# Graph attention layer, then gated edge convolution with normalised node outputs

A Trainium2 kernel in raw Bass, and a series of changes to it. Each change is traced through the code, then its result is given.

Edges are scattered into `NG` = 88 groups of 256 slots in DRAM, each group belonging to one block of 128 nodes. A first sweep loads each group, gathers the `dst` rows, and adds attention-weighted sums from PSUM into `acc`; a node loop of five passes, two blocks each, then divides, normalises and writes the table `tab_d`. A second sweep gathers from that table and runs skewed on the tensor, scalar and vector engines: the early part of a group precedes the late part of the group before it, and bank 3 of `ps` serves both as `psI` and as the output of `last`. A final loop of five passes adds `x1`, normalises and stores the result. Semaphores counted per group or per pass order the hand-overs between engines inside these sweeps and loops, and most between dependent instructions of one engine.

## The inputs

The reference program's inputs, by name, type and shape:

~~~text
x: float32 [1250, 512]
src: int32 [20000]
dst: int32 [20000]
edge_attr_32: float32 [20000, 32]
edge_attr_4: float32 [20000, 4]
L0_gnn_W: float32 [512, 512]
L0_gnn_b: float32 [512]
L0_gnn_a: float32 [1024, 1]
L1_gnn_W_pre0: float32 [128, 128]
L1_gnn_b_pre0: float32 [128]
L1_gnn_W_pre1: float32 [128, 128]
L1_gnn_W_nd0: float32 [128, 128]
L1_gnn_b_nd0: float32 [128]
L1_gnn_W_nd1: float32 [128, 128]
L1_gnn_W_g1: float32 [256, 256]
L1_gnn_b_g1: float32 [256]
L1_gnn_W_g2: float32 [256, 256]
L1_gnn_b_g2: float32 [256]
L1_gnn_W_f1: float32 [32, 32]
L1_gnn_W_f2: float32 [32, 512]
L1_gnn_W_s1: float32 [384, 32]
L1_gnn_W_s2: float32 [32, 512]
L1_gnn_W_o0: float32 [128, 128]
L1_gnn_b_o0: float32 [128]
L1_gnn_W_o1: float32 [128, 128]
~~~

## The kernel

This version passes the check below. Parts that the changes do not touch are left out, as marked.

~~~python
import numpy as np
import concourse.bass as bass
from concourse import mybir
from contextlib import ExitStack
F32 = mybir.dt.float32
F32R = mybir.dt.float32r
I32 = mybir.dt.int32
BF16 = mybir.dt.bfloat16
ALU = mybir.AluOpType
ACT = mybir.ActivationFunctionType
AX = mybir.AxisListType
N, D, E = 1250, 512, 20000
MUL, HID, EA, SH = 128, 32, 32, 4
P = 128
NB = -(-N // P)
NPAD = NB * P
LASTN = N - (NB - 1) * P
EP = 125
EC = E // EP
GE = 2 * P
NG = (E + NB * (GE - 1)) // GE
NT = 2 * NG
assert NG % 4 == 0
ROW = EA + SH + 2
IL, JD = EA + SH, EA + SH + 1
XT = D + 2
TC, ONE = D, D + 1
TW = D + 3 * MUL
R = 4
SLOPE = 0.1
EPS = 1e-5
NS = 4
def build(nc, x, src, dst, edge_rows, W, b, a, W_pre0, b_pre0, W_pre1, W_nd0, b_nd0, W_nd1, W_g1, b_g1,
          W_g2, b_g2, W_f1, W_f2, W_s1, W_s2, W_o0, b_o0, W_o1, out):
    ctx = ExitStack()
    with ctx:
        def sb(name, shape, dt=F32, scope=ctx):
            return scope.enter_context(nc.sbuf_tensor(name, shape, dt))
        def sem(name):
            return ctx.enter_context(nc.semaphore(name))
        slots_d = nc.dram_tensor("slots_d", [P * NT, ROW], F32, kind="Internal").ap()
        xt_d = nc.dram_tensor("xt_d", [NPAD, XT], F32, kind="Internal").ap()
        tab_d = nc.dram_tensor("tab_d", [NPAD, TW], F32, kind="Internal").ap()
# ... lines 44 to 119 left out
        ps = ctx.enter_context(nc.psum_tensor("ps", [P, 8, 512], F32))
# ... lines 121 to 137 left out
        vn = [0]
        def link(eng, ins):
            vn[0] += 1
            ins.then_inc(vc, 1)
            eng.wait_ge(vc, vn[0])
        with nc.Block() as block:
            loads = [0]
            @block.sync
            def _(sp):
# ... lines 147 to 154 left out
                for c in range(NT // 22):
                    sp.dma_start(sd[:, 22 * c:22 * c + 22, :], fill[:, :, :]).then_inc(filled, 16)
                sp.wait_ge(filled, 16 * (NT // 22))
                sp.wait_ge(xt_ready, 1)
                sp.dma_start(xt_d.rearrange("(b p) n -> p b n", p=P), xt[:, :, :]).then_inc(xt_out, 16)
# ... lines 160 to 162 left out
                def load(dst_, src_):
                    loads[0] += 1
                    act.dma_start(dst_, src_).then_inc(in_w, 16)
# ... lines 166 to 188 left out
            NLOADS = 28
# ... lines 190 to 308 left out
        with nc.Block() as block:
            @block.vector
            def _(v):
                def batch(c, h, guard):
                    if guard is not None:
                        v.wait_ge(scattered[h], guard)
                    v.tensor_scalar(stage[:, h, :, :].bitcast(I32), er[:, bass.ds(c, NS), :].bitcast(I32), 0, None, ALU.bitwise_or)
                    v.tensor_copy(stage_pos[:, h, :], rowpos[:, bass.ds(c, NS)]).then_inc(staged, 1)
                batch(0, 0, None)
                batch(NS, 1, None)
                with v.Fori(1, EC // (2 * NS)) as i:
                    for h in range(2):
                        batch(i * (2 * NS) + h * NS, h, i * (16 * NS))
            @block.gpsimd
            def _(g):
                with g.Fori(0, EC // (2 * NS)) as i:
                    for h in range(2):
                        g.wait_ge(staged, i * 2 + (h + 1))
                        g.sem_inc(issue, 1)
                        for k in range(NS):
                            g.indirect_dma_start(slots_d[:, :], bass.IndirectOffsetOnAxis(ap=stage_pos[:, h, k:k + 1], axis=0),
                                                 stage[:, h, k, :], None).then_inc(scattered[h], 16)
                for h in range(2):
                    g.wait_ge(scattered[h], 16 * NS * (EC // (2 * NS)))
# ... lines 333 to 339 left out
        ev = sb("ev", [P, R, 2], scope=sweep1)
        aw = sb("aw", [P, R, 2, P], scope=sweep1)
        ed_in = [sem(f"ed_in{r}") for r in range(R)]
        xg_in = [sem(f"xg_in{r}") for r in range(R)]
        s_done = sem("s_done")
        z_done = sem("z_done")
        zl_done = sem("zl_done")
        e_done = sem("e_done")
        a_done = sem("a_done")
        row_done = sem("row_done")
        acc_done = sem("acc_done")
        issue1 = sem("issue1")
        def turn(eng, body):
            for g in range(R):
                body(g, g, 1)
            with eng.Fori(0, (NG - R) // R) as j:
                for c in range(R):
                    body(j * R + (R + c), c, j + 2)
        def skewed(eng, early, late, after=None):
            for g in range(R):
                early(g, g, 1)
                if g:
                    late(g - 1, g - 1, 1)
                if after:
                    after(g, g, 1)
            with eng.Fori(0, (NG - R) // R) as j:
                for c in range(R):
                    early(j * R + (R + c), c, j + 2)
                    late(j * R + (R + c - 1), (c - 1) % R, j + (2 if c else 1))
                    if after:
                        after(j * R + (R + c), c, j + 2)
            late(NG - 1, R - 1, NG // R)
        def first(g, m):
            return isinstance(g, int) and g < m
        with nc.Block() as block:
            @block.sync
            def _(sp):
                def load(g, r, n):
                    if not first(g, R):
                        sp.wait_ge(a_done, g - (R - 1))
                    sp.dma_start(ed[:, r, :, :], sd2[:, bass.ds(g * 2, 2), :]).then_inc(ed_in[r], 16)
                turn(sp, load)
            @block.gpsimd
            def _(gp):
                def gather(g, r, n):
                    if not first(g, R):
                        gp.wait_ge(row_done, g - (R - 1))
                        gp.sem_inc(issue1, 1)
                    gp.wait_ge(ed_in[r], n * 16)
                    gp.sem_inc(issue1, 1)
                    for k in range(2):
                        gp.indirect_dma_start(xg[:, r, k, :], None, xt_d[:, :],
                                              bass.IndirectOffsetOnAxis(ap=ed[:, r, k, JD:JD + 1].bitcast(I32), axis=0))\
                          .then_inc(xg_in[r], 16)
                turn(gp, gather)
            @block.vector
            def _(v):
                def early(g, r, n):
                    blk_r = v.value_load(gblk[0:1, bass.ds(g, 1)], min_val=0, max_val=NB - 1)
                    v.wait_ge(ed_in[r], n * 16)
                    for k in range(2):
                        ins = v.scalar_tensor_tensor(junk2[:, k, :], iota[:, :], ed[:, r, k, IL:IL + 1],
                                                     s_bc[:, bass.ds(blk_r, 1), :].rearrange("p b n -> p (b n)"),
                                                     ALU.is_equal, ALU.mult, accum_out=sv[:, r, k:k + 1])
                    ins.then_inc(s_done, 1)
                    v.wait_ge(s_done, g + 1)
                    v.wait_ge(xg_in[r], n * 32)
                    v.tensor_tensor(z[:, r, :], sv[:, r, :], xg[:, r, :, TC], ALU.add).then_inc(z_done, 1)
                    v.wait_ge(z_done, g + 1)
                    v.scalar_tensor_tensor(zl[:, r, :], z[:, r, :], SLOPE, z[:, r, :], ALU.mult, ALU.max).then_inc(zl_done, 1)
                def late(g, r, n):
                    v.wait_ge(e_done, g + 1)
                    for k in range(2):
                        ins = v.tensor_scalar(aw[:, r, k, :], iota[:, :], ed[:, r, k, IL:IL + 1], ev[:, r, k:k + 1],
                                              ALU.is_equal, ALU.mult)
                    ins.then_inc(a_done, 1)
                def later(g, r):
                    blk_r = v.value_load(gblk[0:1, bass.ds(g, 1)], min_val=0, max_val=NB - 1)
                    v.wait_ge(row_done, g + 1)
                    u = r % 2
                    if not first(g, 1):
                        v.wait_ge(acc_done, g)
                    dst_ = acc[:, bass.ds(blk_r, 1), :].rearrange("p b n -> p (b n)")
                    v.tensor_tensor(dst_, dst_, ps[:, 2 * u:2 * u + 2, :].rearrange("p b n -> p (b n)")[:, 0:D + 1],
                                    ALU.add).then_inc(acc_done, 1)
                def late_all(g, r, n):
                    late(g, r, n)
                    if not first(g, 1):
                        later(g - 1, (r - 1) % R)
# ... lines 429 to 431 left out
            def _(act):
                def body(g, r, n):
                    act.wait_ge(zl_done, g + 1)
                    act.activation(ev[:, r, :], zl[:, r, :], ACT.Exp).then_inc(e_done, 1)
                turn(act, body)
            @block.tensor
            def _(pe):
                def body(g, r, n):
                    u = r % 2
                    pe.wait_ge(a_done, g + 1)
                    if not first(g, 2):
                        pe.wait_ge(acc_done, g - 1)
                    for k in range(2):
                        pe.matmul(ps[:, 2 * u, :], aw[:, r, k, :], xg[:, r, k, 0:D], start=(k == 0), stop=(k == 1))
                        mm = pe.matmul(ps[:, 2 * u + 1, 0:1], aw[:, r, k, :], xg[:, r, k, ONE:ONE + 1],
                                       start=(k == 0), stop=(k == 1))
                    mm.then_inc(row_done, 1)
                turn(pe, body)
# ... lines 450 to 453 left out
        yT = sb("yT", [P, 2, D], scope=nodes)
        hb = sb("hb", [P, 2, D], scope=nodes)
        stats = sb("stats", [P, 2, 6], scope=nodes)
        mv = sb("mv", [P, 2, 2], scope=nodes)
        sd_ = sb("sd_", [P, 2], scope=nodes)
        rstd = sb("rstd", [P, 2], scope=nodes)
        x1c = sb("x1c", [P, 2, D], scope=nodes)
        xT = sb("xT", [P, 4, GE], scope=nodes)
        sq = sb("sq", [P, 3, GE], scope=nodes)
        n1T = sb("n1T", [P, GE], scope=nodes)
        p0T = sb("p0T", [P, GE], scope=nodes)
        uT = sb("uT", [P, 2, GE], scope=nodes)
        eT = sb("eT", [P, 2, GE], scope=nodes)
        hT = sb("hT", [P, 2, GE], scope=nodes)
        gT = sb("gT", [P, 2, GE], scope=nodes)
        xgT = sb("xgT", [P, 3, GE], scope=nodes)
        tabrow = sb("tabrow", [P, 2, TW], scope=nodes)
        issue3 = sem("issue3")
        q_v = sem("q_v")
        q_a = sem("q_a")
        q_p = sem("q_p")
        tab_out = sem("tab_out")
        VN, AN, PN = 20, 9, 8
        def pair_psum(k0, n):
            return ps[:, k0:k0 + n, :]
        with nc.Block() as block:
            @block.vector
            def _(v):
                link(v, v.tensor_tensor(xt[:, :, 0:D], xt[:, :, 0:D], b_bc[:, :].unsqueeze(1).to_broadcast([P, NB, D]), ALU.add))
                with v.Fori(0, NB // 2) as q:
                    vb = q * VN
                    step = [0]
                    def done(ins):
                        step[0] += 1
                        ins.then_inc(q_v, 1)
                    def own():
                        v.wait_ge(q_v, vb + step[0])
                    two = bass.ds(q * 2, 2)
                    done(v.tensor_scalar(rcp[:, :], acc[:, two, D], 1.0, None, ALU.mult))
                    own()
                    done(v.reciprocal(rcp[:, :], rcp[:, :]))
                    own()
                    v.tensor_scalar(ya[:, 0, :], acc[:, bass.ds(q * 2, 1), 0:D].rearrange("p b n -> p (b n)"), rcp[:, 0:1], None, ALU.mult)
                    done(v.tensor_scalar(ya[:, 1, :], acc[:, bass.ds(q * 2 + 1, 1), 0:D].rearrange("p b n -> p (b n)"), rcp[:, 1:2], None, ALU.mult))
                    v.wait_ge(q_p, q * PN + 2)
                    done(v.tensor_tensor(hb[:, :, :], xt[:, two, 0:D], pair_psum(2, 2), ALU.add))
                    own()
                    for k in range(2):
                        ins = v.bn_stats(stats[:, k, :], hb[:, k, :])
                    done(ins)
                    own()
# ... lines 505 to 507 left out
                    done(ins)
                    v.wait_ge(q_a, q * AN + 2)
                    done(v.reciprocal(rstd[:, :], sd_[:, :]))
                    own()
# ... lines 512 to 515 left out
                    done(v.tensor_scalar(x1[:, two, :], x1c[:, :, :], 1.0, None, ALU.mult))
                    v.wait_ge(q_a, q * AN + 3)
                    done(v.tensor_tensor(sq[:, :, :], xT[:, 1:4, :], xT[:, 1:4, :], ALU.mult))
                    own()
                    done(v.tensor_tensor(sq[:, 0, :], sq[:, 0, :], sq[:, 1, :], ALU.add))
                    own()
                    done(v.tensor_tensor(sq[:, 0, :], sq[:, 0, :], sq[:, 2, :], ALU.add))
                    v.wait_ge(q_p, q * PN + 4)
                    for k in range(2):
                        v.tensor_copy(tabrow[:, k, D:TW], ps[:, 6 + k, 0:3 * MUL])
                    done(v.tensor_scalar(p1h[:, two, :], ps[:, 6:8, 0:3 * MUL], 1.0, None, ALU.mult))
                    own()
                    done(v.tensor_tensor(p1l[:, two, :], ps[:, 6:8, 0:3 * MUL], p1h[:, two, :].bitcast(F32), ALU.subtract))
                    v.wait_ge(q_a, q * AN + 7)
                    done(v.tensor_scalar(eT[:, :, :], eT[:, :, :], 1.0, None, ALU.add))
                    own()
                    done(v.reciprocal(eT[:, :, :], eT[:, :, :]))
                    own()
                    done(v.tensor_tensor(hT[:, :, :], uT[:, :, :], eT[:, :, :], ALU.mult))
                    v.wait_ge(q_a, q * AN + 9)
                    done(v.tensor_tensor(xgT[:, :, :], xT[:, 1:4, :], gT[:, 1, :].unsqueeze(1).to_broadcast([P, 3, GE]), ALU.mult))
                    v.wait_ge(q_p, q * PN + 8)
                    v.tensor_copy(tabrow[:, :, P:D], ps[:, 0:2, P:D])
                    done(v.tensor_tensor(tabrow[:, :, 0:P], ps[:, 0:2, 0:P], bnd_bc[:, :].unsqueeze(1).to_broadcast([P, 2, P]), ALU.add))
# ... lines 540 to 544 left out
            def _(act):
                with act.Fori(0, NB // 2) as q:
                    step = [0]
                    def done(ins):
                        step[0] += 1
                        ins.then_inc(q_a, 1)
                    act.wait_ge(q_p, q * PN + 1)
                    done(act.activation(yT[:, :, :], pair_psum(0, 2), ACT.Copy))
                    act.wait_ge(q_v, q * VN + 6)
                    done(act.activation(sd_[:, :], mv[:, :, 1], ACT.Sqrt, bias=epsc[:, 0:1]))
                    act.wait_ge(q_p, q * PN + 3)
                    done(act.activation(xT[:, :, :], pair_psum(0, 2), ACT.Copy))
                    act.wait_ge(q_v, q * VN + 12)
                    done(act.activation(n1T[:, :], sq[:, 0, :], ACT.Sqrt, scale=1.0 / 3.0))
                    act.wait_ge(q_p, q * PN + 4)
                    done(act.activation(p0T[:, :], ps[:, 2, 0:GE], ACT.Identity, bias=bpre[:, 0:1]))
                    act.wait_ge(q_p, q * PN + 5)
                    for h in range(2):
                        ins = act.activation(uT[:, h, :], ps[:, 3, GE * h:GE * h + GE], ACT.Identity, bias=bg1[:, h:h + 1])
                    done(ins)
                    act.wait_ge(q_a, q * AN + 6)
                    done(act.activation(eT[:, :, :], uT[:, :, :], ACT.Exp, scale=-1.0))
                    act.wait_ge(q_p, q * PN + 6)
                    done(act.activation(P0[:, bass.ds(q * 2, 2), :], ps[:, 2, GE:512].rearrange("p (k n) -> p k n", k=2), ACT.Copy))
                    act.wait_ge(q_p, q * PN + 7)
                    for h in range(2):
                        ins = act.activation(gT[:, h, :], ps[:, 4, GE * h:GE * h + GE], ACT.Identity, bias=bg2[:, h:h + 1])
# ... lines 572 to 575 left out
            def _(pe):
                with pe.Fori(0, NB // 2) as q:
                    pe.wait_ge(q_v, q * VN + 3)
                    for k in range(2):
                        for c in range(4):
                            mm = pe.transpose(ps[:, k, P * c:P * c + P], ya[:, k, P * c:P * c + P], ident[:, :])
                    mm.then_inc(q_p, 1)
                    pe.wait_ge(q_a, q * AN + 1)
                    for k in range(2):
                        for c in range(4):
                            mm = pe.matmul(ps[:, 2 + k, :], yT[:, k, P * c:P * c + P], W_sb[:, c, :], start=(c == 0), stop=(c == 3))
                    mm.then_inc(q_p, 1)
                    pe.wait_ge(q_v, q * VN + 8)
                    for c in range(4):
                        for k in range(2):
                            s_ = x1c[:, k, 0:P] if c == 0 else x1c[:, k, P + c - 1:D:3]
                            mm = pe.transpose(ps[:, c // 2, GE * (c % 2) + P * k:GE * (c % 2) + P * k + P], s_, ident[:, :])
                    mm.then_inc(q_p, 1)
                    pe.wait_ge(q_a, q * AN + 3)
                    pe.matmul(ps[:, 2, 0:GE], wpre0[:, :], xT[:, 0, :], start=True, stop=True)
                    for k in range(2):
                        for c in range(3):
                            mm = pe.matmul(ps[:, 6 + k, P * c:P * c + P], xT[:, 1 + c, P * k:P * k + P], wpre1[:, :], start=True, stop=True)
                    mm.then_inc(q_p, 1)
                    pe.wait_ge(q_a, q * AN + 4)
                    for h in range(2):
                        pe.matmul(ps[:, 3, GE * h:GE * h + GE], wg1[:, 0, P * h:P * h + P], xT[:, 0, :], start=True, stop=False)
                        mm = pe.matmul(ps[:, 3, GE * h:GE * h + GE], wg1[:, 1, P * h:P * h + P], n1T[:, :], start=False, stop=True)
                    mm.then_inc(q_p, 1)
                    pe.wait_ge(q_a, q * AN + 5)
                    for k in range(2):
                        mm = pe.matmul(ps[:, 2, GE + P * k:GE + P * k + P], p0T[:, P * k:P * k + P],
                                       ws1ab[:, :, :].rearrange("p q h -> p (q h)"), start=True, stop=True)
                    mm.then_inc(q_p, 1)
                    pe.wait_ge(q_v, q * VN + 17)
                    for h in range(2):
                        for c in range(2):
                            mm = pe.matmul(ps[:, 4, GE * h:GE * h + GE], wg2[:, c, P * h:P * h + P], hT[:, c, :], start=(c == 0), stop=(c == 1))
                    mm.then_inc(q_p, 1)
                    pe.wait_ge(q_v, q * VN + 18)
                    for k in range(2):
                        pe.matmul(ps[:, k, 0:P], gT[:, 0, P * k:P * k + P], wnd0[:, :], start=True, stop=True)
# ... lines 618 to 621 left out
            def _(sp):
                with sp.Fori(0, NB // 2) as q:
                    sp.wait_ge(q_v, q * VN + 19)
                    sp.dma_start(tab_d[bass.ds(q * GE, GE), :].rearrange("(k p) w -> p k w", p=P), tabrow[:, :, :]).then_inc(tab_out, 16)
                sp.wait_ge(tab_out, 16 * (NB // 2))
            @block.gpsimd
            def _(gp):
                gp.wait_ge(tab_out, 16 * (NB // 2))
                gp.memset(acc[:, :, :], 0.0)
# ... lines 631 to 649 left out
        cc = sb("cc", [P, 2, 3 * P], scope=sweep2)
        msg = W_sb[:, :, :].rearrange("p (u k) n -> p u k n", u=2)
        ed2 = [sem(f"ed2_{r}") for r in range(R)]
        xj_in = [sem(f"xj_in{r}") for r in range(R)]
# ... lines 654 to 659 left out
        prod_ready = sem("prod_ready")
        ip_ready = sem("ip_ready")
        ipT_ready = sem("ipT_ready")
        hid_ready = sem("hid_ready")
        abs_done = sem("abs_done")
        exp_done = sem("exp_done")
        ln_done = sem("ln_done")
        sp_done = sem("sp_done")
        sph_done = sem("sph_done")
        comb_ready = sem("comb_ready")
        s_ready = sem("s_ready")
        s_copied = sem("s_copied")
        f_ready = sem("f_ready")
        w_done = sem("w_done")
        lv = sem("lv")
        msg_ready = sem("msg_ready")
        sum_ready = sem("sum_ready")
        acc2_done = sem("acc2_done")
        LV = 4
        psT, psI, psH, psS = ps[:, 2, :], ps[:, 3, :], ps[:, 4, :], ps[:, 5, :]
        with nc.Block() as block:
            @block.sync
            def _(sp):
                def load(g, r, n):
                    if not first(g, R):
                        sp.wait_ge(msg_ready, g - (R - 1))
                    sp.dma_start(ed[:, r, :, :], sd2[:, bass.ds(g * 2, 2), :]).then_inc(ed2[r], 16)
                turn(sp, load)
            @block.gpsimd
            def _(gp):
                def gather(g, r, n):
                    gp.wait_ge(ed2[r], n * 16)
                    gp.sem_inc(issue2, 1)
                    for k in range(2):
                        gp.indirect_dma_start(xj[:, r, k, :], None, tab_d[:, :],
                                              bass.IndirectOffsetOnAxis(ap=ed[:, r, k, JD:JD + 1].bitcast(I32), axis=0))\
                          .then_inc(xj_in[r], 16)
                turn(gp, gather)
            @block.tensor
            def _(pe):
                def early(g, r, n):
                    blk_r = pe.value_load(gblk[0:1, bass.ds(g, 1)], min_val=0, max_val=NB - 1)
                    pe.wait_ge(oh_ready, g + 1)
                    if not first(g, 1):
                        pe.wait_ge(eaT_ready, g)
                    for k in range(2):
                        pe.transpose(psT[:, P * k:P * k + P], oh[:, r, k, :], ident[:, :])
                    for k in range(2):
                        mm = pe.transpose(psT[0:EA, GE + P * k:GE + P * k + P], ed[:, r, k, 0:EA], ident[:, :])
                    mm.then_inc(tr_ready, 1)
                    pe.wait_ge(ohT_ready, g + 1)
                    if not first(g, 1):
                        pe.wait_ge(prod_ready, g)
                    for k in range(2):
                        for part, tab in enumerate((p1h, p1l)):
                            mm = pe.matmul(ps[:, k, 0:3 * MUL], ohT[:, r, P * k:P * k + P],
                                           tab[:, bass.ds(blk_r, 1), :].rearrange("p b n -> p (b n)"),
                                           start=(part == 0), stop=(part == 1))
                    mm.then_inc(pi_ready, 1)
                    pe.wait_ge(prod_ready, g + 1)
                    if not first(g, 1):
                        pe.wait_ge(ipT_ready, g)
                    for k in range(2):
                        for c in range(3):
                            mm = pe.matmul(psI[:, P * k:P * k + P], prod[:, k, P * c:P * c + P], ident[:, :],
                                           start=(c == 0), stop=(c == 2))
                    mm.then_inc(ip_ready, 1)
                    pe.wait_ge(eaT_ready, g + 1)
                    pe.wait_ge(ipT_ready, g + 1)
                    if not first(g, 1):
                        pe.wait_ge(sp_done, g)
                    pe.matmul(psH[:, 0:GE], ws1c[:, :, :].rearrange("p q h -> p (q h)"), ipT[:, :], start=True, stop=False)
                    pe.matmul(psH[:, 0:GE], P0c[:, r, :], ohT[:, r, :].bitcast(F32), start=False, stop=True)
                    pe.matmul(psH[:, GE:512], wf1r[:, :, :].rearrange("p q h -> p (q h)"), eaT[:, r, :],
                              start=True, stop=True).then_inc(hid_ready, 1)
                def late(g, r, n):
                    u = r % 2
                    pe.wait_ge(comb_ready, g + 1)
                    for k in range(2):
                        if not (k == 0 and first(g, 1)):
                            pe.wait_ge(s_copied, g * 2 + k)
                        pe.matmul(psS, hcomb[:, u, P * k:P * k + P], wstack[:, 0, :], start=True, stop=True).then_inc(s_ready, 1)
                        if k == 0 and not first(g, 1):
                            pe.wait_ge(w_done, g)
                        mm = pe.matmul(ps[:, 6 + k, :], hcomb[:, u, GE + P * k:GE + P * k + P], wstack[:, 1, :], start=True, stop=True)
                    mm.then_inc(f_ready, 1)
                def last(g, r):
                    u = r % 2
                    pe.wait_ge(msg_ready, g + 1)
                    if not first(g, 1):
                        pe.wait_ge(acc2_done, g)
                    for k in range(2):
                        mm = pe.matmul(ps[:, 3, :], oh[:, r, k, :], msg[:, u, k, :], start=(k == 0), stop=(k == 1))
                    mm.then_inc(sum_ready, 1)
                def tail(g, r, n):
                    late(g, r, n)
                    if not first(g, 1):
                        last(g - 1, (r - 1) % R)
                def head(g, r, n):
                    if not first(g, 3):
                        pe.wait_ge(acc2_done, g - 2)
                    early(g, r, n)
                skewed(pe, head, tail)
                last(NG - 1, R - 1)
            @block.scalar
            def _(act):
                def early(g, r, n):
                    blk_r = act.value_load(gblk[0:1, bass.ds(g, 1)], min_val=0, max_val=NB - 1)
                    act.activation(P0c[:, r, :], P0[:, bass.ds(blk_r, 1), :].rearrange("p b n -> p (b n)"), ACT.Copy)
                    act.wait_ge(tr_ready, g + 1)
                    act.activation(ohT[:, r, :], psT[:, 0:GE], ACT.Copy).then_inc(ohT_ready, 1)
                    act.activation(eaT[:, r, :], psT[0:EA, GE:512], ACT.Copy).then_inc(eaT_ready, 1)
                    act.wait_ge(ip_ready, g + 1)
                    act.activation(ipT[:, :], psI[:, 0:GE], ACT.Copy).then_inc(ipT_ready, 1)
                    act.wait_ge(hid_ready, g + 1)
                    act.activation(absx[:, :], psH, ACT.Abs).then_inc(abs_done, 1)
                    act.wait_ge(abs_done, g + 1)
                    act.activation(expx[:, :], absx[:, :], ACT.Exp, scale=-1.0).then_inc(exp_done, 1)
                    act.wait_ge(exp_done, g + 1)
                    if not first(g, 1):
                        act.wait_ge(sp_done, g)
                    act.activation(lnx[:, :], expx[:, :], ACT.Ln, scale=0.5, bias=half[:, 0:1]).then_inc(ln_done, 1)
                    act.wait_ge(sp_done, g + 1)
                    if not first(g, 1):
                        act.wait_ge(comb_ready, g)
                    act.activation(sph[:, :], sp_[:, :], ACT.Copy).then_inc(sph_done, 1)
                def late(g, r, n):
                    for k in range(2):
                        act.wait_ge(s_ready, g * 2 + (k + 1))
                        if k == 0 and not first(g, 1):
                            act.wait_ge(w_done, g)
                        act.activation(S_sb[:, k, :], psS, ACT.Copy).then_inc(s_copied, 1)
                skewed(act, early, late)
            @block.vector
            def _(v):
                def sh(r, k, m):
                    return ed[:, r, k, EA + m:EA + m + 1]
                def early(g, r, n):
                    v.wait_ge(ed2[r], n * 16)
                    if not first(g, R):
                        v.wait_ge(sum_ready, g - (R - 1))
                    for k in range(2):
                        ins = v.tensor_scalar(oh[:, r, k, :], iota[:, :], ed[:, r, k, IL:IL + 1], None, ALU.is_equal)
                    ins.then_inc(oh_ready, 1)
                    v.wait_ge(xj_in[r], n * 32)
                    v.wait_ge(pi_ready, g + 1)
                    if not first(g, 1):
                        v.wait_ge(ip_ready, g)
                    v.tensor_tensor(prod[:, :, :], ps[:, 0:2, 0:3 * MUL], xj[:, r, :, D:TW], ALU.mult).then_inc(prod_ready, 1)
                    v.wait_ge(ln_done, g + 1)
                    v.scalar_tensor_tensor(sp_[:, :], psH, 0.0, lnx[:, :], ALU.max, ALU.add).then_inc(sp_done, 1)
                def split(g, r, n):
                    u = r % 2
                    v.wait_ge(sph_done, g + 1)
                    if not first(g, 2):
                        v.wait_ge(f_ready, g - 1)
                    v.scalar_tensor_tensor(hcomb[:, u, :], sph[:, :].bitcast(F32), odd32[:, 0:1], sp_[:, :],
                                           ALU.mult, ALU.subtract).then_inc(comb_ready, 1)
                def late(g, r, n):
                    u = r % 2
                    v.wait_ge(f_ready, g + 1)
                    v.wait_ge(s_copied, g * 2 + 2)
                    v.tensor_tensor(wv[:, :, :], S_sb[:, :, :], ps[:, 6:8, :], ALU.mult).then_inc(w_done, 1)
                    if not first(g, 2):
                        v.wait_ge(sum_ready, g - 1)
                    v.wait_ge(w_done, g + 1)
                    lb = g * LV
                    for k in range(2):
                        v.tensor_scalar(dd[:, 0, k, :], xj[:, r, k, P:2 * P], sh(r, k, 1), None, ALU.mult)
                        v.scalar_tensor_tensor(t1[:, k, :], xj[:, r, k, 0:P], sh(r, k, 0), wv[:, k, 0:P], ALU.mult, ALU.mult)
                        v.scalar_tensor_tensor(cc[:, k, :].rearrange("p (m n) -> p m n", m=3),
                                               xj[:, r, k, P:D].rearrange("p (m n) -> p m n", m=3), sh(r, k, 0),
                                               wv[:, k, 2 * P:3 * P].unsqueeze(1).to_broadcast([P, 3, P]), ALU.mult, ALU.mult)
                    v.tensor_tensor(bb[:, :, :], wv[:, :, P:2 * P], xj[:, r, :, 0:P], ALU.mult).then_inc(lv, 1)
                    v.wait_ge(lv, lb + 1)
                    for k in range(2):
                        ins = v.scalar_tensor_tensor(dd[:, 1, k, :], xj[:, r, k, 2 * P:3 * P], sh(r, k, 2), dd[:, 0, k, :], ALU.mult, ALU.add)
                    ins.then_inc(lv, 1)
                    for m in range(3):
                        for k in range(2):
                            v.scalar_tensor_tensor(msg[:, u, k, P * (m + 1):P * (m + 2)], bb[:, k, :], sh(r, k, m + 1),
                                                   cc[:, k, P * m:P * m + P], ALU.mult, ALU.add)
                    v.wait_ge(lv, lb + 2)
                    for k in range(2):
                        ins = v.scalar_tensor_tensor(dd[:, 2, k, :], xj[:, r, k, 3 * P:D], sh(r, k, 3), dd[:, 1, k, :], ALU.mult, ALU.add)
                    ins.then_inc(lv, 1)
                    v.wait_ge(lv, lb + 3)
                    v.scalar_tensor_tensor(dd[:, 0, :, :], dd[:, 2, :, :], 1.0 / 3.0 ** 0.5, wv[:, :, 3 * P:D], ALU.mult, ALU.mult).then_inc(lv, 1)
                    v.wait_ge(lv, lb + 4)
                    v.tensor_tensor(msg[:, u, :, 0:P], t1[:, :, :], dd[:, 0, :, :], ALU.add).then_inc(msg_ready, 1)
                def last(g, r):
                    blk_r = v.value_load(gblk[0:1, bass.ds(g, 1)], min_val=0, max_val=NB - 1)
                    v.wait_ge(sum_ready, g + 1)
                    if not first(g, 1):
                        v.wait_ge(acc2_done, g)
                    dst_ = acc[:, bass.ds(blk_r, 1), 0:D].rearrange("p b n -> p (b n)")
                    v.tensor_tensor(dst_, dst_, ps[:, 3, :], ALU.add).then_inc(acc2_done, 1)
                def tail(g, r, n):
                    late(g, r, n)
                    if not first(g, 1):
                        last(g - 1, (r - 1) % R)
                skewed(v, early, tail, split)
                last(NG - 1, R - 1)
        sweep2.close()
        ya = sb("ya2", [P, 2, D])
        yT = sb("yT2", [P, 2, D])
        hb = sb("hb2", [P, 2, D])
        stats = sb("stats2", [P, 2, 6])
        mv = sb("mv2", [P, 2, 2])
        sd_ = sb("sd2_", [P, 2])
        rstd = sb("rstd2", [P, 2])
        rcp = sb("rcp2", [P, 2])
        x1c = sb("x1c2", [P, 2, D])
        f_v = sem("f_v")
        f_a = sem("f_a")
        f_p = sem("f_p")
        out_done = sem("out_done")
        FV = 8
        with nc.Block() as block:
            @block.vector
            def _(v):
                with v.Fori(0, NB // 2) as q:
                    step = [0]
                    fb = q * FV
                    def done(ins):
                        step[0] += 1
                        ins.then_inc(f_v, 1)
                    def own():
                        v.wait_ge(f_v, fb + step[0])
                    two = bass.ds(q * 2, 2)
                    done(v.tensor_tensor(ya[:, :, :], acc[:, two, 0:D], selfx[:, two, :], ALU.add))
                    v.scalar_tensor_tensor(hb[:, :, 0:P], x1[:, two, 0:P], 2.0, bo_bc[:, :].unsqueeze(1).to_broadcast([P, 2, P]),
                                           ALU.mult, ALU.add)
                    done(v.tensor_scalar(hb[:, :, P:D], x1[:, two, P:D], 2.0, None, ALU.mult))
                    own()
                    v.wait_ge(f_p, q * 2 + 2)
                    v.tensor_tensor(hb[:, :, 0:P], hb[:, :, 0:P], ps[:, 2:4, 0:P], ALU.add)
                    for k in range(2):
                        ins = v.tensor_tensor(hb[:, k, P:D].rearrange("p (n m) -> p n m", m=3),
                                              hb[:, k, P:D].rearrange("p (n m) -> p n m", m=3),
                                              ps[:, 2 + k, P:D].rearrange("p (m n) -> p n m", m=3), ALU.add)
                    done(ins)
                    own()
                    for k in range(2):
                        ins = v.bn_stats(stats[:, k, :], hb[:, k, :])
                    done(ins)
                    own()
                    v.sem_inc(issue3, 1)
                    for k in range(2):
                        ins = v.bn_aggr(mv[:, k, :], stats[:, k, :])
                    done(ins)
                    v.wait_ge(f_a, q * 2 + 2)
                    done(v.reciprocal(rstd[:, :], sd_[:, :]))
                    own()
                    for k in range(2):
                        ins = v.tensor_scalar(x1c[:, k, :], hb[:, k, :], mv[:, k, 0:1], rstd[:, k:k + 1], ALU.subtract, ALU.mult)
                    done(ins)
                    v.wait_ge(out_done, q * 16 + 16)
                    done(v.tensor_copy(rcp[:, :], rstd[:, :]))
                    assert step[0] == FV
            @block.scalar
            def _(act):
                with act.Fori(0, NB // 2) as q:
                    act.wait_ge(f_p, q * 2 + 1)
                    act.activation(yT[:, :, :], pair_psum(0, 2), ACT.Copy).then_inc(f_a, 1)
                    act.wait_ge(f_v, q * FV + 5)
                    act.activation(sd_[:, :], mv[:, :, 1], ACT.Sqrt, bias=epsc[:, 0:1]).then_inc(f_a, 1)
# ... lines 927 to 941 left out
            def _(sp):
                with sp.Fori(0, NB // 2) as q:
                    sp.wait_ge(f_v, q * FV + 7)
                    sp.dma_start(out[bass.ds(q * GE, GE), :].rearrange("(k p) w -> p k w", p=P), x1c[:, :, :]).then_inc(out_done, 16)
                sp.wait_ge(out_done, 16 * (NB // 2))
def kernel(x, src, dst, edge_attr_32, edge_attr_4, L0_gnn_W, L0_gnn_b, L0_gnn_a, L1_gnn_W_pre0, L1_gnn_b_pre0,
# ... lines 948 to 960 left out
    args = [nc.dram_tensor(n, v.shape, mybir.dt.from_np(v.dtype), kind="ExternalInput").ap() for n, v in arrays.items()]
    o = nc.dram_tensor("out", [NPAD, D], F32, kind="ExternalOutput").ap()
# ... lines 963 to 966 left out
~~~

## The check

Each version is built for the chip and then run in the instruction-level simulator with its race detector on. The run must end, and the outputs must be finite and agree with the reference within bounds. A version can fail by a data race (a PSUM bank conflict among them), a semaphore race, a deadlock, NaN or inf, wrong values, a read of memory that it has not written, or a refusal by the build. The simulator fills memory that was never written with NaN and refuses most reads of bytes that still belong to an earlier tile.

## Change 1, to the kernel above

~~~diff
--- before.py
+++ after.py
@@ -20,7 +20,8 @@
 GE = 2 * P
 NG = (E + NB * (GE - 1)) // GE
 NT = 2 * NG
-assert NG % 4 == 0
+NG += -NG % 4
+NT = 2 * NG
 ROW = EA + SH + 2
 IL, JD = EA + SH, EA + SH + 1
 XT = D + 2
@@ -888,9 +889,8 @@
                         v.wait_ge(f_v, fb + step[0])
                     two = bass.ds(q * 2, 2)
                     done(v.tensor_tensor(ya[:, :, :], acc[:, two, 0:D], selfx[:, two, :], ALU.add))
-                    v.scalar_tensor_tensor(hb[:, :, 0:P], x1[:, two, 0:P], 2.0, bo_bc[:, :].unsqueeze(1).to_broadcast([P, 2, P]),
-                                           ALU.mult, ALU.add)
-                    done(v.tensor_scalar(hb[:, :, P:D], x1[:, two, P:D], 2.0, None, ALU.mult))
+                    v.tensor_tensor(hb[:, :, 0:P], x1[:, two, 0:P], bo_bc[:, :].unsqueeze(1).to_broadcast([P, 2, P]), ALU.add)
+                    done(v.tensor_copy(hb[:, :, P:D], x1[:, two, P:D]))
                     own()
                     v.wait_ge(f_p, q * 2 + 2)
                     v.tensor_tensor(hb[:, :, 0:P], hb[:, :, 0:P], ps[:, 2:4, 0:P], ALU.add)
~~~

The change replaces the assertion on NG with rounding up to a multiple of four and recomputes NT, and fills hb in the final block from x1 without the factor 2.0. Two things are to be checked: whether the fill loop in steps of 22 covers all NT columns of slots, and whether hb holds the multiple of x1 that the reference adds before normalisation.

`GE` is 256, so `NG = (E + NB * (GE - 1)) // GE` is (20000 + 10 * 255) // 256 = 88. `NG += -NG % 4` adds (-88) % 4, which is 0, and `NT` is again 176. The fill loop makes 176 // 22 = 8 trips of 22 columns, covering 0 to 175, and eight DMAs give the 128 that `sp.wait_ge(filled, 16 * (NT // 22))` asks for. The first place holds.

The kernel above agrees with the reference and puts 2.0 times `x1`, plus `bo_bc` in the first 128 columns, into `hb`. Now `done(v.tensor_copy(hb[:, :, P:D], x1[:, two, P:D]))` and the `tensor_tensor` before it put in 1.0 times `x1`. The terms added afterwards from banks 2 and 3 of `ps` keep their full weight.

`bn_stats`, `bn_aggr` and the step with `ALU.subtract, ALU.mult` remove a row's mean and scale. They cancel a factor only when the whole row carries it. Here one summand is halved and the others are not, so `x1c` holds a differently mixed row, and `out` departs from the reference.

Verdict: it gives wrong values.

Result: the version gave wrong values.

~~~text
output 0 (1250, 512): relative error 2.930e-01 (under 2e-2 is asked for); farthest at (539, 105): -1.1304658651351929 for 0.33757004141807556
~~~

## Change 2, to the kernel above

~~~diff
--- before.py
+++ after.py
@@ -746,14 +746,13 @@
                 def last(g, r):
                     u = r % 2
                     pe.wait_ge(msg_ready, g + 1)
-                    if not first(g, 1):
-                        pe.wait_ge(acc2_done, g)
                     for k in range(2):
                         mm = pe.matmul(ps[:, 3, :], oh[:, r, k, :], msg[:, u, k, :], start=(k == 0), stop=(k == 1))
                     mm.then_inc(sum_ready, 1)
                 def tail(g, r, n):
                     late(g, r, n)
                     if not first(g, 1):
+                        pe.wait_ge(ipT_ready, g + 1)
                         last(g - 1, (r - 1) % R)
                 def head(g, r, n):
                     if not first(g, 3):
~~~

The change removes the tensor engine's wait on acc2_done from last and adds a wait on ipT_ready in tail before last is called. Two things are to be checked: whether every call of last, those after the Fori included, writes ps[:, 3, :] only after the vector engine has added the previous group to acc, and whether ipT_ready reaches g + 1 without depending on that call.

On the tensor engine `skewed(pe, head, tail)` issues head(g), then tail(g-1), which ends in last(g-2). From g = 3 on, head waits `pe.wait_ge(acc2_done, g - 2)`, so sums 0 to g-3 are in `acc` before last(g-2) writes bank 3. Heads end at 87, which covers calls through last(85). After the Fori, last(86) stands behind the wait for `comb_ready` 88, which split(87) raises behind last(85) on the vector queue.

last(87) waits only for `msg_ready` 88. The vector engine raises that in late(87), ahead of its own last(86), which reads `ps[:, 3, :]` once `sum_ready` is 87. The tensor engine, having raised 87, can start last(87) during that read. Nothing orders the two in bank 3. The Trainium skill's PSUM page says the hardware does not arbitrate such a collision, and `start=(k == 0)` replaces group 86's sum.

`ipT_ready` reaches g + 1 from early(g), which precedes tail(g) and itself waits `pe.wait_ge(ipT_ready, g + 1)`. The added wait is already met and carries no news of `acc2_done`.

Verdict: it fails with a data race.

Result: the version failed with a data race.

~~~text
PsumBankConflict: PSUM bank conflict (core 0): DVE READ(ps) and the earlier PE WRITE(ps) both use PSUM bank 3, partitions 0-31, and nothing orders them: the earlier instruction is PE instruction #2641 and engine DVE is only synchronized with PE instructions through #2639. Two engines may not access one 2048-byte PSUM bank within the same 32-partition quadrant at the same time, reads included and whether or not their bytes overlap (here partitions 0-127 on PE and 0-127 on DVE): the bank is one single-ported RAM per partition and the hardware does not arbitrate. On trn2 the NEFF runs to completion and NRT reports TRAINIUM_NC_ERROR_TYPE_PSUM_COLLISION (NRT_EXEC_COMPLETED_WITH_ERR, code 1004), a colliding read can return corrupted data and a colliding Activation or DVE write is mostly dropped; measured for every pairing of a PE write, an Activation read or write and a DVE read or write in one block, clean across quadrants and across banks. Order the two with a semaphore wait, or put them on different banks. (neuron-cc's scheduler fences such pairs, in a pass concourse does not run; Tile serializes the accesses to each PSUM bank.)
[cut]
~~~

## Change 3, to the kernel above

~~~diff
--- before.py
+++ after.py
@@ -20,7 +20,8 @@
 GE = 2 * P
 NG = (E + NB * (GE - 1)) // GE
 NT = 2 * NG
-assert NG % 4 == 0
+NG += -NG % 4
+NT = 2 * NG
 ROW = EA + SH + 2
 IL, JD = EA + SH, EA + SH + 1
 XT = D + 2
@@ -355,19 +356,15 @@
             with eng.Fori(0, (NG - R) // R) as j:
                 for c in range(R):
                     body(j * R + (R + c), c, j + 2)
-        def skewed(eng, early, late, after=None):
+        def skewed(eng, early, late):
             for g in range(R):
                 early(g, g, 1)
                 if g:
                     late(g - 1, g - 1, 1)
-                if after:
-                    after(g, g, 1)
             with eng.Fori(0, (NG - R) // R) as j:
                 for c in range(R):
                     early(j * R + (R + c), c, j + 2)
                     late(j * R + (R + c - 1), (c - 1) % R, j + (2 if c else 1))
-                    if after:
-                        after(j * R + (R + c), c, j + 2)
             late(NG - 1, R - 1, NG // R)
         def first(g, m):
             return isinstance(g, int) and g < m
@@ -675,7 +672,7 @@
         msg_ready = sem("msg_ready")
         sum_ready = sem("sum_ready")
         acc2_done = sem("acc2_done")
-        LV = 4
+        LV = 7
         psT, psI, psH, psS = ps[:, 2, :], ps[:, 3, :], ps[:, 4, :], ps[:, 5, :]
         with nc.Block() as block:
             @block.sync
@@ -746,14 +743,13 @@
                 def last(g, r):
                     u = r % 2
                     pe.wait_ge(msg_ready, g + 1)
-                    if not first(g, 1):
-                        pe.wait_ge(acc2_done, g)
                     for k in range(2):
                         mm = pe.matmul(ps[:, 3, :], oh[:, r, k, :], msg[:, u, k, :], start=(k == 0), stop=(k == 1))
                     mm.then_inc(sum_ready, 1)
                 def tail(g, r, n):
                     late(g, r, n)
                     if not first(g, 1):
+                        pe.wait_ge(ipT_ready, g + 1)
                         last(g - 1, (r - 1) % R)
                 def head(g, r, n):
                     if not first(g, 3):
@@ -808,15 +804,13 @@
                     v.tensor_tensor(prod[:, :, :], ps[:, 0:2, 0:3 * MUL], xj[:, r, :, D:TW], ALU.mult).then_inc(prod_ready, 1)
                     v.wait_ge(ln_done, g + 1)
                     v.scalar_tensor_tensor(sp_[:, :], psH, 0.0, lnx[:, :], ALU.max, ALU.add).then_inc(sp_done, 1)
-                def split(g, r, n):
+                def late(g, r, n):
                     u = r % 2
                     v.wait_ge(sph_done, g + 1)
                     if not first(g, 2):
                         v.wait_ge(f_ready, g - 1)
                     v.scalar_tensor_tensor(hcomb[:, u, :], sph[:, :].bitcast(F32), odd32[:, 0:1], sp_[:, :],
                                            ALU.mult, ALU.subtract).then_inc(comb_ready, 1)
-                def late(g, r, n):
-                    u = r % 2
                     v.wait_ge(f_ready, g + 1)
                     v.wait_ge(s_copied, g * 2 + 2)
                     v.tensor_tensor(wv[:, :, :], S_sb[:, :, :], ps[:, 6:8, :], ALU.mult).then_inc(w_done, 1)
@@ -846,7 +840,9 @@
                     v.wait_ge(lv, lb + 3)
                     v.scalar_tensor_tensor(dd[:, 0, :, :], dd[:, 2, :, :], 1.0 / 3.0 ** 0.5, wv[:, :, 3 * P:D], ALU.mult, ALU.mult).then_inc(lv, 1)
                     v.wait_ge(lv, lb + 4)
-                    v.tensor_tensor(msg[:, u, :, 0:P], t1[:, :, :], dd[:, 0, :, :], ALU.add).then_inc(msg_ready, 1)
+                    v.tensor_tensor(msg[:, u, :, 0:P], t1[:, :, :], dd[:, 0, :, :], ALU.add).then_inc(lv, 3)
+                    v.wait_ge(lv, lb + LV)
+                    v.sem_inc(msg_ready, 1)
                 def last(g, r):
                     blk_r = v.value_load(gblk[0:1, bass.ds(g, 1)], min_val=0, max_val=NB - 1)
                     v.wait_ge(sum_ready, g + 1)
@@ -858,7 +854,7 @@
                     late(g, r, n)
                     if not first(g, 1):
                         last(g - 1, (r - 1) % R)
-                skewed(v, early, tail, split)
+                skewed(v, early, tail)
                 last(NG - 1, R - 1)
         sweep2.close()
         ya = sb("ya2", [P, 2, D])
@@ -888,9 +884,8 @@
                         v.wait_ge(f_v, fb + step[0])
                     two = bass.ds(q * 2, 2)
                     done(v.tensor_tensor(ya[:, :, :], acc[:, two, 0:D], selfx[:, two, :], ALU.add))
-                    v.scalar_tensor_tensor(hb[:, :, 0:P], x1[:, two, 0:P], 2.0, bo_bc[:, :].unsqueeze(1).to_broadcast([P, 2, P]),
-                                           ALU.mult, ALU.add)
-                    done(v.tensor_scalar(hb[:, :, P:D], x1[:, two, P:D], 2.0, None, ALU.mult))
+                    v.tensor_tensor(hb[:, :, 0:P], x1[:, two, 0:P], bo_bc[:, :].unsqueeze(1).to_broadcast([P, 2, P]), ALU.add)
+                    done(v.tensor_copy(hb[:, :, P:D], x1[:, two, P:D]))
                     own()
                     v.wait_ge(f_p, q * 2 + 2)
                     v.tensor_tensor(hb[:, :, 0:P], hb[:, :, 0:P], ps[:, 2:4, 0:P], ALU.add)
~~~

The change rounds NG up, folds split into the vector engine's late, replaces the acc2_done wait with one on ipT_ready, signals msg_ready after lv reaches LV, and adds x1 unscaled into hb. Two things are to be checked: whether each last overwrites ps[:, 3, :] only after its previous sum is read, and whether sp_ still holds group g when late builds hcomb.

The tensor engine's head(g) waits `pe.wait_ge(acc2_done, g - 2)` from g = 3 on, which covers calls through last(85). last(86) follows `comb_ready` 88, raised behind last(85) on the vector queue. last(87) waits only for `msg_ready` 88, which `v.sem_inc(msg_ready, 1)` raises before the vector engine's last(86) reads bank 3. That place is unordered, but only at the sweep's end.

`sp_[:, :]` has no group index. The vector order is now early(0), early(1), late(0). early(1) waits for `ln_done` 2, whose Ln waits for `sp_done` 1 and not 2, and writes group 1 into `sp_`. late(0) then waits for `sph_done` 1, which follows `sp_done` 1, and reads `sp_` with no wait covering that second write. The Trainium skill's Vector page says queue order does not make such a read safe.

Once landed, the bytes are still wrong: `sph` holds group 0, since its next copy waits for `comb_ready` 1, while `sp_` holds group 1. This race comes at the second group, long before group 87. The lost 2.0 on `x1` would show only in the finished output.

Verdict: it fails with a data race.

Result: the version failed with a data race.

~~~text
RaceCondition: Single-core race (core 0)
READ(sp_) without proper synchronization with prior op WRITE(sp_) which is DVE instruction #940, but this READ is only synchronized with DVE instructions through #939.
Prior Instruction I-2485 : DVE TensorScalarPtr wait:S[ln_done]>=2 out=[dt.float32@sp__set:[[512, 128], [1, 512]]] in=[dt.float32@ps_set+2048:[[4096, 128], [1, 512]], 0, dt.float32@lnx_set:[[512, 128], [1, 512]]] op0=AluOpType.max reverse0=False op1=AluOpType.add reverse1=False apply_transpose=False is_tensor_scalar_addr=False is_scalar_tensor_tensor=True is_tensor_tensor_scan=False negate_second_output=False  update:S[sp_done]++1
[cut]
~~~
